# A change to a kernel

A Trainium2 kernel in Tile for eight cores. Each change is traced through the code before it is run; then its result is given, and at the end why.

## The inputs

From the reference program:

~~~python
kernel_name = 'mk_seq_postln_d1_jaxref_r8_66d5f3'
~~~

The reference program's inputs, by name, type and shape, before any split over the cores:

~~~text
L0_attn_x: bfloat16 [2, 2048, 128]
L0_attn_ln_gamma: bfloat16 [128]
L0_attn_ln_beta: bfloat16 [128]
L0_attn_in_proj_w: bfloat16 [512, 128]
L0_attn_conv_w: bfloat16 [256, 1, 4]
L0_attn_conv_b: bfloat16 [256]
L0_attn_x_proj_w: bfloat16 [96, 256]
L0_attn_dt_proj_w: bfloat16 [256, 64]
L0_attn_dt_proj_b: bfloat16 [256]
L0_attn_A_log: bfloat16 [256, 16]
L0_attn_D: bfloat16 [256]
L0_attn_out_proj_w: bfloat16 [128, 256]
L0_ffn_Wg: bfloat16 [128, 8]
L0_ffn_bg: bfloat16 [8]
L0_ffn_W1: bfloat16 [8, 128, 512]
L0_ffn_b1: bfloat16 [8, 512]
L0_ffn_W2: bfloat16 [8, 512, 128]
L0_ffn_b2: bfloat16 [8, 128]
~~~

## The kernel

This version passes the check below.

~~~python
import numpy as np
import ml_dtypes
import concourse.bass as bass
import concourse.tile as tile
from concourse import mybir
F32 = mybir.dt.float32
BF = mybir.dt.bfloat16
HF = mybir.dt.float16
ACTF = mybir.ActivationFunctionType
ALU = mybir.AluOpType
ALL8 = [list(range(8))]
def input_shard_spec():
    return {"L0_attn_x": ("core_a", None, None)}
def _tables():
    un = np.zeros((128, 4, 2, 128))
    red = np.zeros((128, 4, 2, 128))
    for b in range(2):
        for c in range(4):
            for h in range(2):
                for a in range(16):
                    for nh in range(2):
                        src = b * 64 + c * 16 + a
                        dst = nh * 64 + b * 32 + h * 16 + a
                        un[src, c, h, dst] = 1
                        red[dst, c, h, src] = 1
    first = np.zeros((128, 512))
    sb = np.zeros((128, 2), np.float32)
    first[:, 0:128] = np.eye(128)
    first[:, 128:256] = 2 * np.eye(128)
    first[:, 256:320] = np.vstack([np.eye(64), np.eye(64)])
    first[:, 384:512] = np.eye(128)
    first[127, 384:512] -= 1
    sb[:127, 0] = 1
    sb[127, 1] = 1
    bf = ml_dtypes.bfloat16
    return first.astype(bf), sb, un.reshape(128, 1024).astype(bf), red.reshape(128, 1024).astype(bf)
def kernel(tc, ins, outs):
    nc = tc.nc
    I = {k.replace("L0_attn_", "").replace("L0_ffn_", "f_"): v for k, v in ins.items()}
    I = {k: v[tuple(slice(None) for _ in v.shape)] for k, v in I.items()}
    out = outs[0][:, :, :]
    first_np, sb_np, un_np, red_np = _tables()
    t_sb = nc.inline_tensor(sb_np, name="t_sb")
    t_first = nc.inline_tensor(first_np, name="t_first")
    t_un = nc.inline_tensor(un_np, name="t_un")
    t_red = nc.inline_tensor(red_np, name="t_red")
    t_mask = nc.inline_tensor(np.array([[0.0], [1.0], [1.0], [1.0]], np.float32), name="t_mask")
    pid = nc.sync.partition_id()
    c = pid % 4
    from contextlib import ExitStack
    with ExitStack() as st:
        W = st.enter_context(tc.tile_pool(name="w", bufs=1))
        S = st.enter_context(tc.tile_pool(name="s", bufs=1))
        R = st.enter_context(tc.tile_pool(name="r", bufs=2))
        D = st.enter_context(tc.tile_pool(name="dr", bufs=1, space=bass.MemoryType.DRAM))
        PA = st.enter_context(tc.tile_pool(name="pa", bufs=2, space=bass.MemoryType.PSUM))
        PB = st.enter_context(tc.tile_pool(name="pb", bufs=2, space=bass.MemoryType.PSUM))
        PC = st.enter_context(tc.tile_pool(name="pc", bufs=1, space=bass.MemoryType.PSUM))
        PD = st.enter_context(tc.tile_pool(name="pd", bufs=2, space=bass.MemoryType.PSUM))
        PE_ = st.enter_context(tc.tile_pool(name="pe", bufs=1, space=bass.MemoryType.PSUM))
        xt = S.tile([128, 4, 128], BF, name="xt")
        xh = S.tile([12, 128], BF, name="xh")
        tab = W.tile([128, 512], BF, name="tab")
        sbt = W.tile([128, 2], F32, name="sbt")
        w1p = W.tile([128, 8, 512], HF, name="w1p")
        pre = W.tile([128, 2], F32, name="pre")
        eps6 = W.tile([128, 1], F32, name="eps6")
        identb, id2, redA, shift = tab[:, 0:128], tab[:, 128:256], tab[:, 256:384], tab[:, 384:512]
        win = W.tile([128, 2, 2, 128], BF, name="win")
        cw = W.tile([128, 2, 4], BF, name="cw")
        vec = W.tile([128, 8], BF, name="vec")
        xpw = W.tile([96, 256], BF, name="xpw")
        dtw = W.tile([128, 2, 64], BF, name="dtw")
        opw = W.tile([128, 256], BF, name="opw")
        alog = W.tile([128, 8], BF, name="alog")
        unw = W.tile([128, 8, 128], BF, name="unw")
        redw = W.tile([128, 8, 128], BF, name="redw")
        maskt = W.tile([128, 1], F32, name="maskt")
        w1 = W.tile([128, 8, 512], BF, name="w1")
        w2 = W.tile([128, 8, 4, 128], BF, name="w2")
        b2 = W.tile([128, 8, 128], BF, name="b2")
        wg = W.tile([128, 8], BF, name="wg")
        bgt = W.tile([1, 8], BF, name="bgt")
        bgf = W.tile([1, 8], F32, name="bgf")
        wgf = W.tile([128, 8], F32, name="wgf")
        warm = W.tile([128, 512], BF, name="warm")
        identh = W.tile([128, 128], HF, name="identh")
        identf = W.tile([128, 128], F32, name="identf")
        xperm = W.tile([96, 96], BF, name="xperm")
        vecf = W.tile([128, 8], F32, name="vecf")
        ones_b = W.tile([128, 128], BF, name="ones_b")
        ones_f = W.tile([1, 128], F32, name="ones_f")
        nhalf = W.tile([128, 8], F32, name="nhalf")
        dg = W.tile([128, 8, 128], BF, name="dg")
        wz = W.tile([128, 2, 128], HF, name="wz")
        xpt = W.tile([128, 2, 96], BF, name="xpt")
        dtt = W.tile([64, 2, 128], BF, name="dtt")
        owt = W.tile([128, 2, 128], BF, name="owt")
        A = W.tile([128, 8], F32, name="A")
        st6 = S.tile([128, 5, 6], F32, name="st6")
        mv = S.tile([128, 5, 2], F32, name="mv")
        rstd = S.tile([128, 5], F32, name="rstd")
        hT = S.tile([128, 4, 131], HF, name="hT")
        uc = S.tile([128, 2, 4, 128], HF, name="uc")
        sz = S.tile([128, 2, 4, 128], BF, name="sz")
        xd = S.tile([96, 512], HF, name="xd")
        dd = S.tile([128, 4, 2, 2, 128], BF, name="dd")
        uD = S.tile([128, 2, 4, 128], BF, name="uD")
        NA = 3
        ab = [S.tile([128, 8, 514], F32, name=f"ab{i}") for i in range(NA)]
        dbb = [S.tile([128, 8, 514], BF, name=f"dbb{i}") for i in range(2)]
        hsb = [S.tile([128, 8, 514], BF, name=f"hsb{i}") for i in range(2)]
        bcb = [S.tile([128, 2, 8, 512], HF, name=f"bcb{i}") for i in range(2)]
        zt = ab[2][:, 0:2, 2:514]
        xn = bcb[1][:, 0, 0:2, :].rearrange("p j t -> p (j t)")[:, 0:640].rearrange("p (k t) -> p k t", k=5)
        wconv = bcb[1][:, 1, 0:2, :].rearrange("p h (k d) -> p h k d", k=4)
        rc = [S.tile([128, 2, 2, 128], BF, name=f"rc{k}") for k in range(4)]
        bcd = [D.tile([32, 8, 128], HF, name=f"bcd{k}") for k in range(4)]
        yr = [S.tile([128, 256], BF, name=f"yr{k}") for k in range(4)]
        ev = [S.tile([128, 8, 128], BF, name=f"ev{k}") for k in range(4)]
        x1 = S.tile([128, 4, 128], F32, name="x1")
        x1T = S.tile([128, 4, 128], HF, name="x1T")
        acc = S.tile([128, 4, 128], F32, name="acc")
        wgt = S.tile([128, 4, 8], F32, name="wgt")
        fo = S.tile([128, 4, 128], BF, name="fo")
        shared = [t[:] for t in rc + bcd + yr + ev]
        EN = mybir.EngineType
        with tc.collective(replica_groups=ALL8, shared_outs=shared, sems=16) as cc, tc.manual_schedule(
            engines={EN.Pool, EN.DVE, EN.Activation, EN.PE, EN.SP}
        ):
            sm = cc.sems
            x = I["x"]
            ap = bass.AP
            nc.scalar.dma_start(out=cw[:], in_=I["conv_w"].rearrange("(h p) o k -> p h (o k)", p=128))
            nc.scalar.dma_start(out=tab[:], in_=t_first[:, :])
            nc.scalar.dma_start(out=win[:].rearrange("p q h m -> p (q h) m"), in_=I["in_proj_w"].rearrange("(g p) m -> p g m", p=128))
            v0 = x[0, bass.ds(c * 128, 128), :]
            nc.sync.dma_start(
                out=xt[:], in_=ap(v0.tensor, v0.offset, [[128, 128], [512 * 128, 4], [1, 128]], runtime_checks=v0.runtime_checks)
            )
            vh = x[0, bass.ds(c * 128 + 509, 3), :]
            nc.sync.dma_start(
                out=xh[3:12, :], in_=ap(vh.tensor, vh.offset, [[512 * 128, 3], [128, 3], [1, 128]], runtime_checks=vh.runtime_checks)
            )
            nc.sync.dma_start(out=xh[0:3, :], in_=x[0, bass.ds((c * 128 + 2045) % 2048, 3), :])
            nc.scalar.dma_start(out=xpw[:], in_=I["x_proj_w"][:, :])
            nc.scalar.dma_start(out=dtw[:], in_=I["dt_proj_w"].rearrange("(h p) m -> p h m", p=128))
            for i, nm in enumerate(["ln_gamma", "ln_beta"]):
                nc.gpsimd.dma_start(out=vec[:, i : i + 1], in_=I[nm].unsqueeze(1))
            for i, nm in enumerate(["conv_b", "dt_proj_b", "D"]):
                nc.gpsimd.dma_start(out=vec[:, 2 + 2 * i : 4 + 2 * i], in_=I[nm].rearrange("(h p) -> p h", p=128))
            nc.sync.dma_start(out=maskt[:], in_=t_mask[bass.ds(c, 1), :].to_broadcast([128, 1]))
            nc.sync.dma_start(out=unw[:].rearrange("p a b -> p (a b)"), in_=t_un[:, :])
            for nh in range(2):
                for b in range(2):
                    va = I["A_log"][bass.ds(pid * 16, 16), nh * 8 : nh * 8 + 8]
                    nc.sync.dma_start(
                        out=alog[nh * 64 + b * 32 : nh * 64 + b * 32 + 32, :],
                        in_=ap(va.tensor, va.offset, [[128 * 16, 2], [16, 16], [1, 8]], runtime_checks=va.runtime_checks),
                    )
            nc.scalar.dma_start(out=opw[:], in_=I["out_proj_w"][:, :])
            w2v = I["f_W2"].rearrange("e (q h) d -> h e q d", h=128)
            nc.sync.dma_start(out=w1[:], in_=I["f_W1"].rearrange("e d h -> d e h"))
            nc.sync.dma_start(out=w2[:, 0:4], in_=w2v[:, 0:4])
            nc.sync.dma_start(out=redw[:].rearrange("p a b -> p (a b)"), in_=t_red[:, :])
            nc.vector.memset(warm[:], 0.0)
            scr = [PD.tile([128, 512], F32, name="pd")]
            def keep(n):
                for _ in range(n):
                    nc.tensor.matmul(scr[0][:], warm[:, 0:128], warm[:], start=True, stop=True)
            keep(10)
            nc.gpsimd.memset(nhalf[:], -0.5)
            nc.gpsimd.memset(eps6[:], 1e-6)
            nc.scalar.activation(pre[:, 0:1], warm[:, 0:1], ACTF.Sqrt)
            nc.gpsimd.tensor_copy(vecf[:], vec[:])
            nc.vector.tensor_copy(identh[:], identb)
            nc.vector.tensor_copy(xperm[:, 0:64], identb[0:96, 0:64])
            nc.vector.tensor_copy(
                xperm[:, 64:96].rearrange("p (n q j) -> p n q j", n=2, q=2),
                identb[0:96, 64:96].rearrange("p (q n j) -> p n q j", n=2, q=2),
            )
            nc.vector.memset(mv[:, 4, :], 1.0)
            nc.vector.tensor_tensor(
                out=dg[:],
                in0=identb.unsqueeze(1).to_broadcast([128, 8, 128]),
                in1=cw[:].rearrange("p h k -> p (h k)").unsqueeze(2).to_broadcast([128, 8, 128]),
                op=ALU.mult,
            )
            for h in range(2):
                ps = PA.tile([128, 4, 128], F32, name="ps")
                nc.tensor.matmul(ps[:], win[:, 0, h, :], dg[:, 4 * h : 4 * h + 4, :], start=True, stop=True)
                nc.scalar.copy(wconv[:, h], ps[:])
            pw_ = PC.tile([128, 4, 128], F32, name="py")
            for h in range(2):
                nc.tensor.matmul(pw_[:, h, :], win[:, 1, h, :], identb, start=True, stop=True)
            for k in range(4):
                nc.vector.bn_stats(st6[:, k, :], xt[:, k, :])
            nc.vector.bn_stats(st6[0:12, 4, :], xh[:])
            for k in range(4):
                nc.vector.bn_aggr(mv[:, k, :], st6[:, k, :])
            nc.vector.bn_aggr(mv[0:12, 4, :], st6[0:12, 4, :])
            nc.scalar.activation(rstd[:], mv[:, :, 1], ACTF.Sqrt, bias=eps6[:, 0:1])
            nc.vector.reciprocal(rstd[:], rstd[:])
            pe1 = PE_.tile([128, 4, 128], F32, name="pe")
            for h in range(2):
                nc.tensor.matmul(pe1[:, h, 0:96], xpw[:, h * 128 : h * 128 + 128], xperm[0:96, 0:96], start=True, stop=True)
                nc.tensor.matmul(pe1[0:64, 2 + h, :], dtw[:, h, :], identb, start=True, stop=True)
            nc.scalar.copy(xpt[:], pe1[:, 0:2, 0:96])
            nc.scalar.copy(dtt[:], pe1[0:64, 2:4, :])
            nc.scalar.activation(pre[:, 1:2], warm[:, 0:1], ACTF.Silu)
            keep(7)
            for k in range(4):
                nc.vector.tensor_scalar(xn[:, k, :], xt[:, k, :], mv[:, k, 0:1], rstd[:, k : k + 1], ALU.subtract, ALU.mult)
            nc.vector.tensor_scalar(xn[0:12, 4, :], xh[:], mv[0:12, 4, 0:1], rstd[0:12, 4:5], ALU.subtract, ALU.mult)
            ps = PD.tile([128, 4, 128], F32, name="pd")
            for k in range(4):
                nc.tensor.matmul(ps[:, k, :], xn[:, k, :], identh[:], start=True, stop=True)
            ps2 = PE_.tile([128, 512], F32, name="pe")
            nc.tensor.matmul(ps2[:, 0:12], xn[0:12, 4, :], identh[0:12, 0:12], start=True, stop=True)
            keep(4)
            nc.vector.tensor_scalar(hT[:, 0:2, 3:131], ps[:, 0:2], vecf[:, 0:1], vecf[:, 1:2], ALU.mult, ALU.add)
            nc.scalar.activation(hT[:, 2:4, 3:131], ps[:, 2:4], ACTF.Identity, bias=vecf[:, 1:2], scale=vecf[:, 0:1])
            nc.vector.tensor_scalar(
                hT[:, :, 0:3], ps2[:, 0:12].rearrange("p (k t) -> p k t", k=4), vecf[:, 0:1], vecf[:, 1:2], ALU.mult, ALU.add
            )
            nc.vector.tensor_scalar_mul(hT[:, 0, 0:3], hT[:, 0, 0:3], maskt[:, 0:1])
            nc.vector.tensor_copy(wz[:], pw_[:, 0:2, :])
            for h in range(2):
                ps = PA.tile([128, 4, 128], F32, name="ps")
                for kk in range(4):
                    nc.tensor.matmul(ps[:], wconv[:, h, kk, :], hT[:, :, kk : kk + 128], start=(kk == 0), stop=(kk == 3))
                nc.scalar.activation(uc[:, h], ps[:], ACTF.Silu, bias=vecf[:, 2 + h : 3 + h])
            pz = [PC.tile([128, 512], F32, name="py"), PE_.tile([128, 512], F32, name="pe")]
            for h in range(2):
                nc.tensor.matmul(pz[h][:], wz[:, h, :], hT[:, :, 3:131], start=True, stop=True)
            px = PD.tile([128, 512], F32, name="pd")
            for h in range(2):
                nc.tensor.matmul(px[0:96, :], xpt[:, h, :], uc[:, h], start=(h == 0), stop=(h == 1))
            nc.vector.tensor_copy(xd[0:64, :], px[0:64, :])
            nc.vector.tensor_copy(xd[64:96, :], px[64:96, :])
            n0 = n1 = 0
            for k in range(4):
                n0 = cc.remote_dma_broadcast_einops(bcd[k][:], xd[64:96, k * 128 : k * 128 + 128], remote_sem=sm[k], repeat="R n t -> S n R t")
            for h in range(2):
                ps = PA.tile([128, 4, 128], F32, name="ps")
                nc.tensor.matmul(ps[:], dtt[:, h, :], xd[0:64, :], start=True, stop=True)
                nc.scalar.activation(dd[:, :, 0, h, :], ps[:], ACTF.Softplus, bias=vecf[:, 4 + h : 5 + h])
            for h in range(2):
                nc.vector.tensor_tensor(out=dd[:, :, 1, h, :], in0=dd[:, :, 0, h, :], in1=uc[:, h], op=ALU.mult)
            for k in range(4):
                n1 = cc.remote_dma_broadcast_einops(
                    rc[k][:].rearrange("p a b d -> p (a b d)"),
                    dd[:, k].rearrange("p a b d -> p (a b d)"),
                    remote_sem=sm[4 + k],
                    rearrange="R (S a) f -> S (R a) f",
                    sizes={"a": 16},
                )
            for k in range(4):
                cc.wait_inc(sm[k], n0, acquire=[bcd[k][:]])
                cc.wait_inc(sm[4 + k], n1, acquire=[rc[k][:]])
            keep(8)
            for t in ab:
                nc.gpsimd.memset(t[:, :, 0:2], 0.0)
            for t in dbb:
                nc.gpsimd.memset(t[:, :, 0:2], 0.0)
            nc.gpsimd.memset(ones_b[:], 1.0)
            nc.gpsimd.memset(ones_f[:], 1.0)
            nc.gpsimd.memset(b2[:], 0.0)
            nc.scalar.activation(A[:], alog[:], ACTF.Exp)
            nc.vector.tensor_scalar_mul(A[:], A[:], -1.0)
            for h in range(2):
                nc.scalar.activation(zt[:, h], pz[h][:], ACTF.Tanh, scale=0.5)
            for h in range(2):
                nc.vector.tensor_scalar_mul(uD[:, h], uc[:, h], vecf[:, 6 + h : 7 + h])
            for h in range(2):
                nc.vector.scalar_tensor_tensor(
                    sz[:, h].rearrange("p k t -> p (k t)"), zt[:, h], 1.0, pz[h][:], ALU.add, ALU.mult
                )
            po_ = PD.tile([128, 4, 128], F32, name="pd")
            for h in range(2):
                nc.tensor.matmul(po_[:, h, :], opw[:, h * 128 : h * 128 + 128], identb, start=True, stop=True)
            nc.vector.tensor_scalar_mul(owt[:], po_[:, 0:2, :], 0.5)
            nc.vector.tensor_copy(identf[:], identb)
            def load_moe():
                nc.sync.dma_start(out=b2[0:1], in_=I["f_b2"].unsqueeze(0))
                nc.sync.dma_start(out=sbt[:], in_=t_sb[:, :])
                nc.sync.dma_start(out=wg[:], in_=I["f_Wg"][:, :])
                nc.sync.dma_start(out=bgt[:], in_=I["f_bg"].unsqueeze(0))
            def shift_w1(e):
                p = PA.tile([128, 512], F32, name="ps")
                nc.tensor.matmul(p[:], shift, w1[:, e, :], start=True, stop=True)
                nc.scalar.copy(w1p[0:127, e, :], p[0:127])
            def load_bc(k, q, lo=0, hi=8):
                bc = bcb[k % 2]
                for nh in range(2):
                    for b in range(2):
                        p0 = nh * 64 + b * 32
                        src = bcd[k][q * 8 + nh * 16 + lo : q * 8 + nh * 16 + hi, 4 * b : 4 * b + 4, :]
                        src = src.rearrange("n c t -> n (c t)").unsqueeze(0).to_broadcast([32, hi - lo, 512])
                        nc.sync.dma_start(out=bc[p0 : p0 + 32, q, lo:hi], in_=src)
            pdl = {}
            dut = {}
            pdu = {}
            def unperm_u(k):
                pdu[k] = PA.tile([128, 512], F32, name="ps")
                unperm_(k, 1, pdu[k])
                dut[k] = R.tile([128, 512], BF, name="du", bufs=4)
                nc.scalar.copy(dut[k][:], pdu[k][:])
            def unperm_d(k):
                pdl[k] = PB.tile([128, 512], F32, name="pb")
                unperm_(k, 0, pdl[k])
            def unperm_(k, q, pp):
                for c4 in range(4):
                    for h in range(2):
                        nc.tensor.matmul(
                            pp[:, c4 * 128 : c4 * 128 + 128], unw[:, c4 * 2 + h, :], rc[k][:, q, h, :], start=(h == 0), stop=(h == 1)
                        )
            def exp_(n):
                k, j = divmod(n, 8)
                nc.scalar.activation(ab[k % NA][:, j, 2:514], pdl[k][:], ACTF.Exp, scale=A[:, j : j + 1])
            def db(p, eng):
                k, q = divmod(p, 4)
                eng.tensor_tensor(
                    out=dbb[k % 2][:, 2 * q : 2 * q + 2, 2:514],
                    in0=dut[k][:].unsqueeze(1).to_broadcast([128, 2, 512]),
                    in1=bcb[k % 2][:, 0, 2 * q : 2 * q + 2],
                    op=ALU.mult,
                )
            def col(p):
                k, q = divmod(p, 4)
                if k:
                    nc.vector.tensor_copy(dbb[k % 2][:, 2 * q : 2 * q + 2, 1:2], hsb[(k - 1) % 2][:, 2 * q : 2 * q + 2, 513:514])
            def scan(n):
                k, j = divmod(n, 8)
                nc.vector.tensor_tensor_scan(hsb[k % 2][:, j], ab[k % NA][:, j], dbb[k % 2][:, j], 0.0, ALU.mult, ALU.add)
            def hc(n, eng):
                k, j = divmod(n, 8)
                eng.tensor_tensor(out=dbb[k % 2][:, j, 2:514], in0=hsb[k % 2][:, j, 2:514], in1=bcb[k % 2][:, 1, j], op=ALU.mult)
            py = {}
            cnt = {}
            def red(n):
                k, j = divmod(n, 8)
                i = cnt.get(k, 0)
                cnt[k] = i + 1
                if i == 0:
                    py[k] = PC.tile([128, 512], F32, name="py")
                p = py[k]
                if k < 3:
                    nc.tensor.matmul(p[:], redA, dbb[k % 2][:, j, 2:514], start=(i == 0), stop=(i == 7))
                    if i == 7:
                        ya = R.tile([128, 512], BF, name="ya")
                        nc.scalar.copy(ya[:], p[:])
                        py[k] = ya
                else:
                    for h in range(2):
                        for c4 in range(4):
                            nc.tensor.matmul(
                                p[:, h * 128 : h * 128 + 128],
                                redw[:, c4 * 2 + h, :],
                                dbb[k % 2][:, j, 2 + c4 * 128 : 2 + c4 * 128 + 128],
                                start=(i == 0 and c4 == 0 and h == 0),
                                stop=(i == 7 and c4 == 3 and h == 1),
                                skip_group_check=True,
                            )
                    if i == 7:
                        ycopy(k, p)
            def ycopy(k, p):
                ys = R.tile([128, 256], BF, name="ys")
                nc.scalar.copy(ys[:], p[:, 0:256])
                py[k] = ys
            def red2(k):
                p = PA.tile([128, 512], F32, name="ps")
                for h in range(2):
                    for c4 in range(4):
                        nc.tensor.matmul(
                            p[:, h * 128 : h * 128 + 128],
                            redw[:, c4 * 2 + h, :],
                            py[k][:, c4 * 128 : c4 * 128 + 128],
                            start=(c4 == 0 and h == 0),
                            stop=(c4 == 3 and h == 1),
                            skip_group_check=True,
                        )
                ycopy(k, p)
            def ysend(k):
                n = cc.remote_dma_broadcast_einops(yr[k][:], py[k][:], remote_sem=sm[8 + k], rearrange="R (S a) f -> S (R a) f", sizes={"a": 16})
                cc.wait_inc(sm[8 + k], n, acquire=[yr[k][:]])
            s3 = {}
            def s3a(k):
                yg = R.tile([128, 2, 128], BF, name="yg")
                nc.vector.tensor_tensor(out=yg[:], in0=yr[k][:].rearrange("p (h t) -> p h t", h=2), in1=uD[:, :, k, :], op=ALU.add)
                nc.vector.tensor_tensor(out=yg[:], in0=yg[:], in1=sz[:, :, k, :], op=ALU.mult)
                s3[k] = yg
            def s3a_pe(k):
                yg = s3[k]
                po = PE_.tile([128, 512], F32, name="pe")
                po = po[:, 0:128]
                nc.tensor.matmul(po, id2, xt[:, k, :], start=True, stop=False)
                for h in range(2):
                    nc.tensor.matmul(po, yg[:, h, :], owt[:, h, :], start=False, stop=(h == 1))
                s3[k] = po
            def ln_stats(src):
                s6 = R.tile([128, 6], F32, name="s6")
                m2 = R.tile([128, 2], F32, name="m2")
                nc.vector.bn_stats(s6[:], src)
                nc.vector.bn_aggr(m2[:], s6[:])
                rs = R.tile([128, 1], F32, name="rs")
                nc.vector.tensor_scalar_add(rs[:], m2[:, 1:2], 1e-5)
                nc.gpsimd.tensor_tensor(out=rs[:], in0=rs[:], in1=nhalf[:, 0:1], op=ALU.pow)
                return m2, rs
            def s3b(k):
                s3[k] = (s3[k],) + ln_stats(s3[k])
            def s3c(k):
                po, m2, rs = s3[k]
                nc.vector.tensor_scalar(x1[:, k, :], po, m2[:, 0:1], rs[:, 0:1], ALU.subtract, ALU.mult)
            def s3c_pe(k):
                pt = PE_.tile([128, 512], F32, name="pe")[:, 0:128]
                nc.tensor.transpose(pt, x1[:, k, :], identf[:])
                x1Tf = R.tile([128, 128], F32, name="x1Tf")
                nc.scalar.activation(x1T[:, k, :], pt, ACTF.Identity, bias=sbt[:, 1:2], scale=sbt[:, 0:1])
                nc.scalar.copy(x1Tf[:], pt)
                s3[k] = x1Tf
            def s3c_lg(k):
                x1Tf = s3[k]
                pg = PE_.tile([128, 512], F32, name="pe")
                nc.tensor.matmul(pg[:, 0:8], x1Tf[:], wgf[:], start=True, stop=False)
                nc.tensor.matmul(pg[:, 0:8], ones_f[:], bgf[:], start=False, stop=True)
                s3[k] = pg
            def s3d(k):
                pg = s3[k]
                m8 = R.tile([128, 8], F32, name="m8")
                nc.vector.max(m8[:], pg[:, 0:8])
                nm = R.tile([128, 1], F32, name="nm")
                nc.vector.tensor_scalar_mul(nm[:], m8[:, 0:1], -0.5)
                th = R.tile([128, 8], F32, name="th")
                nc.scalar.activation(th[:], pg[:, 0:8], ACTF.Tanh, bias=nm[:, 0:1], scale=0.5)
                s3[k] = (pg, m8, th)
            def s3e(k):
                pg, m8, th = s3[k]
                dn = R.tile([128, 8], F32, name="dn")
                nc.vector.tensor_scalar(dn[:], th[:], -1.0, 1.0, ALU.mult, ALU.add)
                nc.vector.reciprocal(dn[:], dn[:])
                ex = R.tile([128, 8], F32, name="ex")
                su = R.tile([128, 1], F32, name="su")
                nc.vector.scalar_tensor_tensor(ex[:], th[:], 1.0, dn[:], ALU.add, ALU.mult, accum_out=su[:])
                nc.vector.reciprocal(su[:], su[:])
                nc.vector.scalar_tensor_tensor(ex[:], pg[:, 0:8], m8[:, 1:2], ex[:], ALU.is_ge, ALU.mult)
                nc.vector.tensor_scalar_mul(wgt[:, k, :], ex[:], su[:, 0:1])
            gts = {}
            pos = {}
            def moe1(k, e):
                ph = PA.tile([128, 4, 128], F32, name="ps")
                for q in range(4):
                    nc.tensor.matmul(ph[:, q, :], w1p[:, e, q * 128 : q * 128 + 128], x1T[:, k, :], start=True, stop=True)
                g = R.tile([128, 4, 128], BF, name="g", bufs=6)
                nc.scalar.activation(g[:], ph[:], ACTF.Gelu)
                gts[k, e] = g
            banks = []
            used = [0]
            owner = {}
            def moe2(k, e):
                if not banks:
                    banks.extend([PD.tile([128, 512], F32, name="pd"), PD.tile([128, 512], F32, name="pd"), PB.tile([128, 512], F32, name="pb"), PB.tile([128, 512], F32, name="pb")])
                i = used[0] % len(banks)
                if owner.get(i) in pos:
                    moe_dve(*owner[i])
                owner[i] = (k, e)
                po = banks[i][:, 0:128]
                used[0] += 1
                nc.tensor.matmul(po, ones_b[:], b2[:, e, :], start=True, stop=False)
                for q in range(4):
                    nc.tensor.matmul(po, gts[k, e][:, q, :], w2[:, e, q, :], start=False, stop=(q == 3))
                pos[k, e] = po
            def moe_pe(k, e):
                if e < 8:
                    moe1(k, e)
                if e >= 1:
                    moe2(k, e - 1)
            def moe_dve(k, e):
                if (k, e) not in pos:
                    return
                nc.vector.scalar_tensor_tensor(
                    acc[:, k, :], pos.pop((k, e)), wgt[:, k, e : e + 1], x1[:, k, :] if e == 0 else acc[:, k, :], ALU.mult, ALU.add
                )
            def fin_a(k):
                s3[k] = ln_stats(acc[:, k, :])
            ov = out.rearrange("b (k c p) d -> b k p c d", k=4, c=4, p=128)
            def fin_b(k):
                m2, rs = s3[k]
                nc.vector.tensor_scalar(fo[:, k, :], acc[:, k, :], m2[:, 0:1], rs[:, 0:1], ALU.subtract, ALU.mult)
            def fin_c(k):
                n = cc.remote_dma_broadcast_einops(ev[k][:], fo[:, k, :], remote_sem=sm[12 + k], repeat="R p f -> S p R f")
                cc.wait_inc(sm[12 + k], n, acquire=[ev[k][:]])
                for b in range(2):
                    nc.sync.dma_start(out=ov[b, k], in_=ev[k][:, 4 * b : 4 * b + 4, :])
            load_bc(0, 0, 0, 4)
            load_bc(0, 0, 4, 8)
            load_bc(0, 1)
            load_bc(1, 0)
            load_bc(1, 1)
            unperm_u(0)
            unperm_d(0)
            db(0, nc.vector)
            for n in range(8):
                exp_(n)
                if n == 3:
                    unperm_u(1)
                    unperm_d(1)
            for n in range(8, 16):
                exp_(n)
                if n == 9:
                    unperm_u(2)
                    unperm_d(2)
            for n in range(16, 24):
                exp_(n)
                if n == 17:
                    unperm_u(3)
            load_moe()
            nc.gpsimd.dma_start(out=w1p[127:128], in_=I["f_b1"].unsqueeze(0))
            for p in range(1, 4):
                db(p, nc.gpsimd)
            load_bc(2, 0)
            nc.sync.dma_start(out=w2[:, 4:8], in_=w2v[:, 4:8])
            slots = {}
            pslots = {}
            mslots = {}
            def put(n, f, *a):
                slots.setdefault(n, []).append((f, a))
            def putp(n, f, *a):
                pslots.setdefault(n, []).append((f, a))
            for k, n0_ in ((0, 13), (1, 21), (2, 29)):
                put(n0_, s3a, k)
                putp(n0_ + 1, s3a_pe, k)
                put(n0_ + 2, s3b, k)
                put(n0_ + 4, s3c, k)
                putp(n0_ + 5, s3c_pe, k)
                putp(n0_ + 6, s3c_lg, k)
                put(n0_ + 7, s3d, k)
                put(n0_ + 8, s3e, k)
            mcount = {n: 1 for n in range(19, 28)}
            mcount.update({27: 2, 28: 1, 29: 2, 30: 1, 31: 2})
            todo = [(k, e) for k in range(2) for e in range(9)]
            late = []
            for n in sorted(mcount):
                for _ in range(mcount[n]):
                    k, e = todo.pop(0)
                    mslots.setdefault(n, []).append((k, e))
                    if e >= 1:
                        lag = 2 if n < 27 else 1
                        if n + lag < 32:
                            put(n + lag, moe_dve, k, e - 1)
                        else:
                            late.append((k, e - 1))
            on_pool = {8, 10, 12, 16, 18, 20, 24, 25, 26, 27, 28}
            pool_q = []
            dve_q = []
            red_q = []
            for n in range(32):
                k, j = divmod(n, 8)
                if n % 2 == 0 and n // 2 + 4 < 16:
                    db(n // 2 + 4, nc.gpsimd)
                for m in [m for m in pool_q if m <= n - 1]:
                    hc(m, nc.gpsimd)
                    pool_q.remove(m)
                if n == 10:
                    unperm_d(3)
                if n % 2 and (n + 1) // 2 < 16:
                    col((n + 1) // 2)
                scan(n)
                (pool_q if n in on_pool else dve_q).append(n)
                red_q.append(n)
                if j == 7:
                    for m in dve_q:
                        hc(m, nc.vector)
                    dve_q = []
                for f, a_ in pslots.get(n, ()):
                    f(*a_)
                for m in [m for m in red_q if m <= n - 3 - (m in on_pool) or (j == 0 and m < n)]:
                    red(m)
                    red_q.remove(m)
                if j == 1 and k >= 1:
                    red2(k - 1)
                if 10 <= n < 18:
                    exp_(n + 14)
                    shift_w1(n - 10)
                if n == 18:
                    nc.scalar.copy(bgf[:], bgt[:])
                    nc.scalar.copy(wgf[:], wg[:])
                if n < 15:
                    keep(2)
                elif n == 15:
                    scr[0] = PB.tile([128, 512], F32, name="pb")
                for k_, e in mslots.get(n, ()):
                    moe_pe(k_, e)
                for f, a_ in slots.get(n, ()):
                    f(*a_)
                if 15 <= n < 19:
                    keep(1)
                lag = 2 if n < 6 else 1
                for m in [m for m in dve_q if m <= n - lag]:
                    hc(m, nc.vector)
                    dve_q.remove(m)
                if j == 2 and k >= 1:
                    ysend(k - 1)
                if n == 10:
                    load_bc(2, 1)
                    load_bc(3, 0)
                if j == 7 and k == 1:
                    load_bc(3, 1)
            for m in red_q:
                red(m)
            ysend(3)
            s3c(2)
            s3c_pe(2)
            while todo:
                k, e = todo.pop(0)
                moe_pe(k, e)
                late.append((k, e - 1))
            s3c_lg(2)
            for k, e in late:
                moe_dve(k, e)
            moe_pe(2, 0)
            s3d(2)
            moe_pe(2, 1)
            s3e(2)
            fin_a(0)
            moe_pe(2, 2)
            moe_dve(2, 0)
            fin_b(0)
            fin_c(0)
            moe_pe(2, 3)
            moe_dve(2, 1)
            fin_a(1)
            moe_pe(2, 4)
            moe_dve(2, 2)
            fin_b(1)
            fin_c(1)
            s3a(3)
            s3a_pe(3)
            moe_pe(2, 5)
            moe_dve(2, 3)
            s3b(3)
            moe_pe(2, 6)
            moe_dve(2, 4)
            s3c(3)
            moe_pe(2, 7)
            s3c_pe(3)
            moe_dve(2, 5)
            moe_pe(2, 8)
            moe_dve(2, 6)
            moe_dve(2, 7)
            banks.append(PC.tile([128, 512], F32, name="py"))
            moe_pe(3, 0)
            s3c_lg(3)
            s3d(3)
            moe_pe(3, 1)
            fin_a(2)
            s3e(3)
            moe_pe(3, 2)
            moe_pe(3, 3)
            moe_dve(3, 0)
            moe_pe(3, 4)
            fin_b(2)
            fin_c(2)
            for e in range(5, 9):
                moe_dve(3, e - 4)
                moe_pe(3, e)
            for e in range(5, 8):
                moe_dve(3, e)
            fin_a(3)
            fin_b(3)
            fin_c(3)
~~~

## The check

Each version is built for the chip and then run in the instruction-level simulator with its race detector on. The run must end, and the outputs must be finite and agree with the reference within bounds. A version can fail by a data race, a semaphore race, a deadlock, NaN or inf, wrong values, a read of memory that it has not written, or a refusal by the build. The simulator fills memory that was never written with NaN and refuses most reads of bytes that still belong to an earlier tile. Tile gives a tile its slot at its first write; tiles of one tag take their slots in the order in which the code first writes them, while other ready work may be reordered; a deadlock over slots is found when the kernel is built. The race detector takes semaphore waits and drains, with what follows from them, as order. Queue order serves between TensorE's matmuls and transposes, except in the row-tile case below; on another engine it does not order a compute instruction's write after an earlier compute instruction's read, whatever the distance. It also counts as data races, when nothing orders them, two engines on one PSUM bank and 32-partition quadrant, reads included; two matmuls from different row tiles of one tiling mode into one bank and quadrant; and two Pool instructions in which different Q7 cores both read or both write the same 16 partitions, the cores being counted from each operand's start partition. A wait on an engine's compute instruction covers its earlier compute instructions. Most reads of SBUF or PSUM bytes last written under another tensor's name are refused, padding included.

## Change 1, to the kernel above

~~~diff
--- before.py
+++ after.py
@@ -536,8 +536,7 @@
                 putp(n0_ + 6, s3c_lg, k)
                 put(n0_ + 7, s3d, k)
                 put(n0_ + 8, s3e, k)
-            mcount = {n: 1 for n in range(19, 28)}
-            mcount.update({27: 2, 28: 1, 29: 2, 30: 1, 31: 2})
+            mcount = {19: 1, 20: 1, 21: 2, 22: 1, 23: 2, 24: 1, 25: 1, 27: 2, 28: 2, 29: 1, 30: 2, 31: 2}
             todo = [(k, e) for k in range(2) for e in range(9)]
             late = []
             for n in sorted(mcount):
@@ -546,8 +545,9 @@
                     mslots.setdefault(n, []).append((k, e))
                     if e >= 1:
                         lag = 2 if n < 27 else 1
-                        if n + lag < 32:
-                            put(n + lag, moe_dve, k, e - 1)
+                        at = max(n + lag, 21 + 8 * k)
+                        if at < 32:
+                            put(at, moe_dve, k, e - 1)
                         else:
                             late.append((k, e - 1))
             on_pool = {8, 10, 12, 16, 18, 20, 24, 25, 26, 27, 28}
@@ -611,61 +611,58 @@
             ysend(3)
             s3c(2)
             s3c_pe(2)
-            while todo:
-                k, e = todo.pop(0)
-                moe_pe(k, e)
-                late.append((k, e - 1))
-            s3c_lg(2)
             for k, e in late:
                 moe_dve(k, e)
             moe_pe(2, 0)
+            s3c_lg(2)
             s3d(2)
             moe_pe(2, 1)
+            moe_pe(2, 2)
             s3e(2)
+            s3a(3)
+            moe_pe(2, 3)
+            s3a_pe(3)
+            s3b(3)
+            moe_dve(2, 0)
+            moe_dve(2, 1)
+            moe_pe(2, 4)
+            s3c(3)
+            moe_pe(2, 5)
+            s3c_pe(3)
+            moe_dve(2, 2)
+            moe_dve(2, 3)
+            moe_pe(2, 6)
+            s3c_lg(3)
+            s3d(3)
+            moe_pe(2, 7)
+            moe_dve(2, 4)
+            s3e(3)
+            banks.append(PC.tile([128, 512], F32, name="py"))
+            moe1(3, 0)
+            moe2(2, 7)
             fin_a(0)
-            moe_pe(2, 2)
-            moe_dve(2, 0)
+            moe_dve(2, 5)
             fin_b(0)
             fin_c(0)
-            moe_pe(2, 3)
-            moe_dve(2, 1)
+            moe_pe(3, 1)
             fin_a(1)
-            moe_pe(2, 4)
-            moe_dve(2, 2)
+            moe_dve(2, 6)
             fin_b(1)
             fin_c(1)
-            s3a(3)
-            s3a_pe(3)
-            moe_pe(2, 5)
-            moe_dve(2, 3)
-            s3b(3)
-            moe_pe(2, 6)
-            moe_dve(2, 4)
-            s3c(3)
-            moe_pe(2, 7)
-            s3c_pe(3)
-            moe_dve(2, 5)
-            moe_pe(2, 8)
-            moe_dve(2, 6)
+            moe_pe(3, 2)
             moe_dve(2, 7)
-            banks.append(PC.tile([128, 512], F32, name="py"))
-            moe_pe(3, 0)
-            s3c_lg(3)
-            s3d(3)
-            moe_pe(3, 1)
             fin_a(2)
-            s3e(3)
-            moe_pe(3, 2)
             moe_pe(3, 3)
             moe_dve(3, 0)
-            moe_pe(3, 4)
+            moe_dve(3, 1)
             fin_b(2)
             fin_c(2)
+            moe_pe(3, 4)
+            moe_dve(3, 2)
             for e in range(5, 9):
-                moe_dve(3, e - 4)
                 moe_pe(3, e)
-            for e in range(5, 8):
-                moe_dve(3, e)
+                moe_dve(3, e - 2)
+            moe_dve(3, 7)
             fin_a(3)
             fin_b(3)
             fin_c(3)
~~~

### Trace

1. The diff, hunk by hunk.
   - `mcount` becomes one dict: it alters how many `moe_pe` calls fall in each trip 19..31, so it touches PA tag `ps`, tag `g`, the four `banks`, and `todo`.
   - `at = max(n + lag, 21 + 8 * k)` alters the trip of `moe_dve` (DVE, `acc`, `wgt`, `x1`).
   - The tail loses `while todo`, and moves `s3c_lg(2)`, the whole `s3*(3)` chain (tag `pe`, `yr[3]`, semaphore `sm[11]`), `banks.append` (tag `py`), the `fin_*` calls (`sm[12..15]`) and the `moe_*` calls of k=2,3. `moe_pe(2, 8)` and `moe_pe(3, 0)` become `moe1(3, 0)` and `moe2(2, 7)`.

2. Does the new `mcount` drain `todo`, now that the `while` loop is gone? The sum is 1+1+2+1+2+1+1+2+2+1+2+2 = 18. `todo` has 2 × 9 = 18 entries. Nothing is dropped and `todo.pop(0)` never meets an empty list.

3. The placement by trip: 19 (0,0); 20 (0,1); 21 (0,2),(0,3); 22 (0,4); 23 (0,5),(0,6); 24 (0,7); 25 (0,8); 27 (1,0),(1,1); 28 (1,2),(1,3); 29 (1,4); 30 (1,5),(1,6); 31 (1,7),(1,8). Is `x1T` there in time? `s3c_pe` sits in `pslots` at n0+5: trip 18 for k=0 and 26 for k=1. First reads are trips 19 and 27. `w1p` is filled at trips 10..17 by `shift_w1`, and row 127 by an earlier DMA. These reads have written bytes.

4. `moe_dve` reads `wgt[:, k]`, written by `s3e` at n0+8: trip 21 and trip 29. Placement of the updates:
   - (0,0) goes to 22; (0,1),(0,2) to 23; (0,3) to 24; (0,4),(0,5) to 25; (0,6) to 26; (0,7) to 27.
   - (1,0) would go to 28, but `max(28, 29)` gives 29; (1,1),(1,2) to 29; (1,3) to 30; (1,4),(1,5) to 31; (1,6),(1,7) go to `late`.
   
   At trip 29 `slots[29]` holds `s3e(1)` and `s3a(2)` ahead of the three updates, because the `for k, n0_` loop runs before the `mcount` loop. So weights precede use.

5. Can the eager call in `moe2` beat `s3e`? With four banks, i = used % 4. (0,0)..(0,3) take banks 0..3 at trips 20,21,21,22. At trip 23 `moe2(0,4)` takes bank 0, whose owner (0,0) was popped at 22. Then `moe2(0,5)` takes bank 1, whose owner (0,1) is still in `pos`, as `mslots` run before `slots`. `moe_dve(0,1)` is emitted there, after `s3e(0)` of trip 21 and after (0,0); the later slot call returns at `if (k, e) not in pos`. Trip 24: bank 2, owner (0,2), popped at 23. Trip 25: bank 3, owner (0,3), popped at 24. Trip 27: `moe2(1,0)`, bank 0, owner (0,4), popped at 25. Trip 28: banks 1 and 2, owners popped at 25 and 26. Trip 29: bank 3, owner (0,7), popped at 27. Trip 30: banks 0 and 1, owners (1,0),(1,1), popped at 29. Trip 31: banks 2 and 3, owners (1,2),(1,3), popped at 29 and 30. No sum is overwritten before it is read, and the order of e into `acc` stays ascending, with `x1` only at e = 0.

6. Tail banks. Used = 16 at entry.
   - `moe2(2,0)` bank 0 (owner (1,4) gone at 31), (2,1) bank 1 (gone at 31), (2,2) bank 2 and (2,3) bank 3 (owners (1,6),(1,7) cleared by the `late` loop).
   - (2,4) used 20 bank 0, after `moe_dve(2, 0)`; (2,5) bank 1, after `moe_dve(2, 1)`; (2,6) bank 2, after `moe_dve(2, 2)`.
   - Then `banks.append` makes the modulus 5: (2,7) used 23, bank 3, owner (2,3), already popped.
   - (3,0) used 24, bank 4, the new `py`; (3,1) bank 0, owner (2,4) popped; (3,2) bank 1, owner (2,5) popped; (3,3) bank 2, owner (2,6) popped; (3,4) bank 3, owner (2,7) popped; (3,5) bank 4, owner (3,0) popped; (3,6) bank 0; (3,7) bank 1, owner (3,2) popped.

   The modulus change does not land on a live bank.

7. Does each bank hold one accumulation group? `moe2` issues its bias matmul with `start=True` and four more, closing at q = 3, before another group uses that bank. The Trainium skill's PSUM page warns that a second `first_mm` in an open group's bank destroys the first; no two groups are open in one bank here.

8. Tag `pe` has one buffer, so a tile read after its successor's first write could be a slot deadlock. Order of uses: `s3a_pe(2)` 30, `s3b(2)` 31, `s3c(2)`, `s3c_pe(2)`, `s3c_lg(2)`, `s3d(2)`, `s3e(2)`, then `s3a_pe(3)`, `s3b(3)`, `s3c(3)`, `s3c_pe(3)`, `s3c_lg(3)`, `s3d(3)`, `s3e(3)`. The last read of pg(2), the `is_ge` line of `s3e(2)`, precedes `s3a_pe(3)`. The chains do not interleave.

9. Other tags. `py`: p of k=3 is last read by `ycopy(3, p)` before `ysend(3)`, so the appended tile may have the slot. `g` with bufs=6: at most two are live together, as g(2,7) and g(3,0) are. `ps` with bufs=2: each is read by its Gelu at once. `m2`/`rs`: the pairs s3b(3)/s3c(3), fin_a/fin_b for 0, 1, 2 and 3 follow one another without overlap. `m8`, `th`: one chain at a time. `x1Tf(2)` is read before `x1Tf(3)` exists. `pb`: the `scr` tile is last written by `keep(1)` at trip 18, the banks come at 20.

10. `s3[k]` reuse: `fin_a(2)` overwrites `s3[2]` after `s3e(2)`; `fin_a(3)` after `s3e(3)`. `fin_a(0)` needs (0,7): trip 27. `fin_a(1)` needs (1,7): `late`. `fin_a(2)` follows `moe_dve(2, 7)`, `fin_a(3)` follows `moe_dve(3, 7)`. For k=3, x1 and x1T come from `s3c(3)` and `s3c_pe(3)`, ahead of `moe1(3, 0)`; the first use of `wgt[:, 3]` follows `s3e(3)`.

11. Could pulling `s3a(3)` forward hang the cores on one another? It reads `yr[3]`, acquired in `ysend(3)`, which stays ahead of it. Each core's send needs only its own `py[3]`, finished before. All cores run the same order, and the sends remain `ysend(3)`, fin 0, 1, 2, 3 on distinct semaphores, so each has its own count. Which engine carries the wait is not printed, yet no send to a peer needs a later one from it.

12. PSUM conflicts between engines: in `s3d`, DVE's `max` and ACT's `Tanh` both read pg, but `nm` is derived from `m8` and is the activation's bias, so a true dependency orders them. `s3e` reads pg after using `th`. The moved neighbours that are live together sit in separate tiles, hence separate banks, and Tile orders each bank's matmul, read and next matmul. No new Pool instruction appears; `pow` in `ln_stats` keeps its operands at partition 0.

13. Weighing: no fault was found. The riskiest new access is `moe2(0,5)` at trip 23, rewriting bank 1 while (0,1) is pending; `if owner.get(i) in pos: moe_dve(*owner[i])` closes it, with `s3e(0)` already issued at trip 21. The modulus change is next and closes by the count in step 6. The forecast is that the version passes.

Verdict before the run: it passes the check (chance of passing: 92 in 100).

### Result

The version passed the check.

## Why change 1 passed

A near version read memory that it had not written, or went out of bounds:

~~~text
concourse.bass_interp.WorkerFailure: Worker process crashed during simulation: 1 (exit code 1), 2 (exit code 1), 3 (exit code 1), 4 (exit code 1), 6 (exit code 1), 7 (exit code 1), 8 (exit code 1)
Worker 1 raised RuntimeError: Attempt to read data for sbuf tensor wgt_197 (id: 77) accessed memory that's uninitialized
(The other workers' errors are in this exception's `raised`, and on stderr.)
~~~

From that version to this one:

~~~diff
--- before.py
+++ after.py
@@ -546,6 +546,7 @@
                     if e >= 1:
                         lag = 2 if n < 27 else 1
-                        if n + lag < 32:
-                            put(n + lag, moe_dve, k, e - 1)
+                        at = max(n + lag, 21 + 8 * k)
+                        if at < 32:
+                            put(at, moe_dve, k, e - 1)
                         else:
                             late.append((k, e - 1))
~~~

The easiest place to break is the read of `wgt[:, k, e : e + 1]` in `moe_dve`. `wgt[:, k, :]` is written only by `s3e(k)`, in slot n0+8: trip 21 for k=0 and trip 29 for k=1.

The new `mcount` puts (1,0) and (1,1) in trip 27, where `lag` is 1. The update of (1,0) would therefore land in trip 28, one trip ahead of `s3e(1)`. In the original `mcount`, (1,1) came in trip 28 and the update in 29.

`at = max(n + lag, 21 + 8 * k)` moves that one call to 29 and no other; for k=0 the earliest is already 22. Within slot 29 `s3e(1)` goes first, because the `put` loop over `(0, 13), (1, 21), (2, 29)` runs before the `mcount` loop.

The near version differs in these lines alone, and its run stopped on `wgt_197` as uninitialized. The message names no instruction, but the trip-28 update of (1,0) is the only call these lines move, so it is that read. The rule comes from the message and the check: bytes must be written before they are read. Tile takes dependencies from the order in which the code writes the accesses. Here that order would have put the read first.

The bank turns also hold: every owner is popped before its bank is rewritten.

On a chip. No chip run of this version is shown, and a pass in the simulator leaves that open.

The trace in hindsight. The forecast was right. Step 4 decided it: it has the two `s3e` trips, the (1,0) update moved from 28 to 29, and the order inside slot 29. The recount of placements, bank owners and the modulus-5 tail agrees with steps 3, 5 and 6. 

Step 13 ranked "`moe2(0,5)` at trip 23" as the riskiest access; the near version's run points to step 4's place instead.

Step 11 left open "Which engine carries the wait": `cc.wait_inc` by default executes nothing and holds no engine; later accesses of `yr[3]` wait. The pass settles the doubts about slots and about a hang in the simulator.

To carry over. When work is packed into earlier trips of a software-pipelined schedule, compare each consumer's new trip with the trip that writes its weights, and check the order of calls inside a shared trip.
